# A change to a kernel

A Trainium2 kernel in raw Bass. Each change is traced through the code before it is run; then its result is given, and at the end why.

## The inputs

From the reference program:

~~~python
kernel_name = 'mk_sandwich_d1_jaxref_r8_7ae69b'
~~~

The reference program's inputs, by name, type and shape:

~~~text
L0_attn_x: float32 [2, 2048, 128]
L0_attn_qkv_w: float32 [128, 384]
L0_attn_qkv_b: float32 [384]
L0_attn_rq_w: float32 [128, 32]
L0_attn_rq_b: float32 [32]
L0_attn_rkv_w: float32 [128, 64]
L0_attn_rkv_b: float32 [64]
L0_attn_rout_w: float32 [32, 128]
L0_attn_rout_b: float32 [128]
L0_attn_out_w: float32 [128, 128]
L0_attn_out_b: float32 [128]
L0_attn_gl_w: float32 [8, 1]
L0_attn_gr_w: float32 [8, 1]
L0_ffn_W_router: float32 [128, 4]
L0_ffn_W1: float32 [4, 128, 512]
L0_ffn_b1: float32 [4, 512]
L0_ffn_Wo: float32 [512, 128]
L0_ffn_bo: float32 [128]
L0_ffn_ln_gamma: float32 [128]
L0_ffn_ln_beta: float32 [128]
~~~

## The kernel

This version passes the check below. Parts that the changes do not touch are left out, as marked.

~~~python
from contextlib import ExitStack
import concourse.bass as bass
from concourse import mybir
F32 = mybir.dt.float32
BF16 = mybir.dt.bfloat16
F32R = mybir.dt.float32r
ACT = mybir.ActivationFunctionType
ALU = mybir.AluOpType
AX = mybir.AxisListType
P = 128
B, S, D = 2, 2048, 128
T = B * S
NB = T // P
BB = S // P
H, HD = 16, 8
LH, LHD, LD = 4, 8, 32
NLAT = 64
LCH = S // NLAT
PC = P // LCH
E, I = 4, 512
IT = I // P
CH = 512
NCH = T // CH
CT = CH // P
RING = 8
# ... lines 26 to 33 stand in the diff
MROW = 96
KALL = MROW + 2
NEG = -float(2 ** 100)
SCALE = HD ** -0.5
VW = HD + 1
UN = H // 2
SELECTED = (0, 2, 3, 4, 6)
EPS = 1e-5
LN_EPS = 1e-12
class Step:
    def __init__(self, i, k, period, count):
        self.i, self.k, self.period, self.count = i, k, period, count
    def __add__(self, d):
        return Step(self.i, self.k + d, self.period, self.count)
    def __sub__(self, d):
        return self + (-d)
    def mod(self, m):
        return self.k % m
    def times(self, a, b=0):
        if isinstance(self.i, int):
            return a * (self.period * self.i + self.k) + b
        return self.i * (a * self.period) + (a * self.k + b)
    def over(self, m, a=1, b=0):
        whole = a * (self.k // m) + b
        return whole if isinstance(self.i, int) else self.i * (a * self.period // m) + whole
    @property
    def live(self):
        return not isinstance(self.i, int) or 0 <= self.period * self.i + self.k < self.count
LAG = 5
class Signal:
    def __init__(self, sem, owner, per=1):
        self.sem, self.owner, self.per, self.credit = sem, owner, per, LAG * per
    def after(self, step, k=None):
        k = self.per if k is None else k
        if isinstance(step.i, int) and step.times(1) >= step.count:
            step, k = Step(0, step.count - 1, step.period, step.count), self.per
        value = step.times(self.per, k + self.credit)
        return max(value, 0) if isinstance(value, int) else value
def stand(eng, passed):
    eng.sem_inc(passed, 1)
def keep_warm(nc, bank, filler, count):
    for _ in range(count):
        nc.tensor.matmul(bank, filler[:, 0:P], filler[:], start=True, stop=True)
def open_signals(eng, name, signals):
    for sig in signals:
        if sig.owner == name:
            eng.sem_inc(sig.sem, sig.credit)
class Held:
    def __init__(self, sb, sb_attend):
        self.of_ffn(sb)
        self.of_attend(sb_attend)
    def of_attend(self, sb):
        self.wout = sb("wout", [D, D])
# ... lines 87 to 106 stand in the diff
        self.wr = sb("wr", [D, E])
# ... lines 108 to 121 stand in the diff
        self.gamma = sb("gamma", [P, D])
        self.beta = sb("beta", [P, D])
class InputNorm:
    def __init__(self, nc, sb, sem, X, eps_col, mhalf):
        self.nc, self.X, self.eps_col, self.mhalf = nc, X, eps_col, mhalf
# ... lines 127 to 143 left out
    def deviations(self, pool, n):
# ... lines 145 to 149 left out
        self.nc.gpsimd.tensor_tensor(self.rstd[:, u], self.ve[:], self.mhalf[:], ALU.pow).then_inc(self.s_rs.sem, 1)
# ... lines 151 to 158 left out
def load_parts(sp, n, side, held, scratch, s_load):
    r = n.mod(RING)
    src, dst = bass.ds(n.times(P), LC * P), slice(r * P, (r + LC) * P)
    tile, order = ((held.qst, PARTS_Q), (held.kst, PARTS_K))[side]
    for row, part in enumerate(order):
# ... lines 164 to 174 stand in the diff
             c_ident, c_maskq, c_maskk, c_valid, c_heads, c_latrow, c_latcol, c_inpool, c_sel, c_third, c_prio, out):
    with ExitStack() as ctx:
        def sb(name, shape, dt=F32):
# ... lines 178 to 184 stand in the diff
        ident = sb("ident", [P, P])
        identb = sb("identb", [P, P], BF16)
        eps_col = sb("eps_col", [P, CT])
        eps12_col = sb("eps12_col", [P, CT])
# ... lines 189 to 224 stand in the diff
        def ps(name, shape, dt=F32):
            return ctx.enter_context(nc.psum_tensor(name, shape, dt))
        def sem(name):
            return ctx.enter_context(nc.semaphore(name))
        signals = []
# ... lines 230 to 236 stand in the diff
        wrout = sb("wrout", [LD, D])
        bq = sb("bq", [P, 1])
        bk = sb("bk", [P, 1])
        bv = sb("bv", [P, D])
        brq = sb("brq", [LD, 1])
        brk = sb("brk", [LD, 1])
        brv = sb("brv", [LD, 1])
        head_rows = sb("head_rows", [LD, LH])
        warm = sb("warm", [P, CT])
        stats = sb("stats", [P, 2, CT, 6])
        mv = sb("mv", [P, 2, CT, 2])
        var_eps = sb("var_eps", [P, 2, CT])
# ... lines 249 to 258 stand in the diff
        rvT = sb("rvT", [LD, B * NLAT])
        rv_bd = sb("rv_bd", [LD, B, LH, NLAT])
        psT = [ps(f"psT{u}", [P, CH]) for u in range(2)]
        psQ = ps("psQ", [P, CH])
        psK = ps("psK", [P, CH])
        psV = ps("psV", [P, CH])
        psR = ps("psR", [P, CH])
        psL = ps("psL", [P, CH])
        psW = ps("psW", [P, CH])
# ... lines 268 to 274 stand in the diff
        s_rstd = signal("s_rstd", "pool", 2)
        s_xn = signal("s_xn", "dve")
        s_xT = signal("s_xT", "pe")
# ... lines 278 to 286 left out
        s_vt = signal("s_vt", "dve")
# ... lines 288 to 291 left out
        s_clear_late = sem("s_clear_late")
        s_ones = sem("s_ones")
        s_prep = sem("s_prep")
        s_lat = sem("s_lat")
        s_latc = sem("s_latc")
# ... lines 297 to 313 left out
        def clear(eng, first, last, tiles=(), tokens=slice(0, RING * P), done=s_clear):
            for tile in tiles or (held.qst, held.kst):
                eng.memset(tile[:, first:last, tokens].bitcast(F32), 0.0).then_inc(done, 1)
        block = ctx.enter_context(nc.Block())
        @block.sync
        def _(sp):
            for u in range(2):
                sp.sem_inc(s_out[u], STORES)
            def load(c):
                u = c.mod(2)
                sp.dma_start(X[:, bass.ds(c.times(CT), CT), :],
                             x_dram[:, bass.ds(c.times(CT), CT), :]).then_inc(s_x[u], 16)
            for k in range(2):
                load(chunk(0, k))
            def store(c):
                u = c.mod(2)
                cols = bass.ds(c.times(CH), CH)
                for side, parts in enumerate((q_parts, k_parts)):
# ... lines 332 to 340 stand in the diff
            def emit(c):
                if (c + 4).live:
                    sp.wait_ge(s_stats.sem, s_stats.after(c + 2))
                    load(c + 4)
                if isinstance(c.i, int) and c.k < 0:
                    for dst, src in later[c.k + 2::2]:
                        sp.dma_start(dst, src).then_inc(s_later, 16)
                if c.live:
                    store(c)
                if isinstance(c.i, int) and c.k >= NCH - 4:
                    first_blocks(c.k - NCH + 4)
# ... lines 352 to 371 stand in the diff
            nc.vector.memset(filler[:], 1.0).then_inc(s_filler, 1)
# ... lines 373 to 379 stand in the diff
                u = c.mod(2)
                dve.wait_ge(s_x[u], c.over(2, 16, 16))
                dve.wait_ge(s_rstd.sem, s_rstd.after(c - 2))
                for t in range(CT):
                    nc.vector.bn_stats(stats[:, u, t, :], X[:, c.times(CT, t), :]).then_inc(s_stats.sem, 1)
# ... lines 385 to 388 left out
            def norm(c):
# ... lines 390 to 396 left out
            def evacuate(c):
                u = c.mod(2)
                for side, (bias, bank, ready) in enumerate(((bq, psQ, s_q), (bk, psK, s_k))):
                    dve.wait_ge(s_hi.sem, s_hi.after(c, side + 1))
                    dve.wait_ge(s_lo.sem, s_lo.after(c - 2, side + 1))
                    nc.vector.scalar_tensor_tensor(out=resid[:, u, side], in0=bank[:], scalar=bias[:, 0:1],
# ... lines 403 to 411 stand in the diff
                if (c + 2).live:
                    statistics(c + 2)
                if isinstance(c.i, int) and c.k == 0:
                    dve.wait_ge(s_w, all_weights)
                if c.live:
                    evacuate(c)
                if (c + 2).live:
                    norm(c + 2)
            schedule(dve, emit)
            nc.vector.tensor_copy(identb[:], ident[:]).then_inc(s_consts, 1)
            dve.wait_ge(s_pool.sem, s_pool.credit + NCH)
            nc.vector.tensor_scalar(pooled[:], psL[:, 2 * P:2 * P + B * NLAT], 1.0 / LCH, None, ALU.mult).then_inc(s_latc, 1)
            dve.wait_ge(s_later, 16 * len(later))
            dve.wait_ge(s_lat, 2)
            nc.vector.tensor_scalar(rkT[:], psL[0:LD, 0:B * NLAT], brk[:, 0:1], None,
                                    ALU.add).then_inc(s_latc, 1)
            nc.vector.tensor_scalar(rvT[:], psL[0:LD, P:P + B * NLAT], brv[:, 0:1], None,
                                    ALU.add).then_inc(s_latc, 1)
            dve.wait_ge(s_latc, 3)
            rows = head_rows[:].unsqueeze(2).broadcast_to([LD, LH, NLAT])
            def per_head(tile, b):
# ... lines 433 to 445 stand in the diff
            open_signals(pool, "pool", signals)
            pool.wait_ge(s_consts, 4)
            def deviations(c):
# ... lines 449 to 451 left out
                nc.gpsimd.tensor_tensor(var_eps[:, u], mv[:, u, :, 1], eps_col[:], ALU.add).then_inc(s_rstd.sem, 1)
                pool.wait_ge(s_rstd.sem, s_rstd.after(c, 1))
                nc.gpsimd.tensor_tensor(rstd[:, u], var_eps[:, u], mhalf[:], ALU.pow).then_inc(s_rstd.sem, 1)
            def low_parts(c):
                u = c.mod(2)
                for side in range(2):
                    pool.wait_ge(s_mid.sem, s_mid.after(c, side + 1))
# ... lines 459 to 461 left out
            def emit(c):
                if (c + 2).live:
                    deviations(c + 2)
                if c.live:
                    low_parts(c)
# ... lines 467 to 473 stand in the diff
                        clear(nc.gpsimd, *CLEARED[2], (tile,), slice(HALF, RING * P), s_clear_late)
            schedule(pool, emit)
        @block.scalar
        def _(act):
            open_signals(act, "act", signals)
            for dst, src in weights:
                act.dma_start(dst, src).then_inc(s_w, 16)
            act.wait_ge(s_consts, 3)
            nc.scalar.activation(warm[:], eps_col[:], ACT.Copy)
            act.wait_ge(s_w, all_weights)
            def transposed(c):
                u = c.mod(2)
                act.wait_ge(s_xT.sem, s_xT.after(c))
                nc.scalar.activation(xnT[:, u], psT[u][:], ACT.Copy).then_inc(s_xTc.sem, 1)
            def high_parts(c):
                u = c.mod(2)
                act.wait_ge(s_out[u], c.over(2, STORES, STORES))
# ... lines 491 to 494 left out
            def evacuate(c):
# ... lines 496 to 499 left out
                for side in range(2):
                    act.wait_ge(s_res.sem, s_res.after(c, side + 1))
                    nc.scalar.activation(split[:, u, side, 1], resid[:, u, side], ACT.Copy)\
                      .then_inc(s_mid.sem, 1)
            def emit(c):
                if c.live:
                    high_parts(c)
                if (c + 1).live:
                    transposed(c + 1)
                if c.live:
# ... lines 510 to 518 stand in the diff
            pe.wait_ge(s_filler, 1)
            keep_warm(nc, psW[:], filler, 35)
# ... lines 521 to 548 left out
            def emit(c):
                if c.live:
                    products(c)
                if (c + 1).live:
                    transpose(c + 1)
                if c.live:
                    more_products(c)
# ... lines 556 to 558 left out
            pe.wait_ge(s_latc, 1)
# ... lines 560 to 564 left out
            pe.wait_ge(s_latc, 3 + B)
            pe.wait_ge(s_rqs.sem, s_rqs.credit + NCH)
            for b in range(B):
                for g in range(2):
                    last = nc.tensor.matmul(psR[:, (2 * b + g) * D:(2 * b + g + 1) * D],
                                            rv_bd[:, b, 2 * g:2 * g + 2].rearrange("r h l -> r (h l)"),
# ... lines 571 to 577 stand in the diff
        def ps(name, shape, dt=F32):
            return ctx.enter_context(nc.psum_tensor(name, shape, dt))
        def sem(name):
            return ctx.enter_context(nc.semaphore(name))
        signals = []
        def signal(name, owner, per=1):
# ... lines 584 to 593 stand in the diff
        mrest = sb("mrest", [P, H])
        mT = sb("mT", [2 * H, 2, P], BF16)
        probs = sb("probs", [P, UN, 2 * 2 * P])
        pvs = sb("pvs", [P, 2, 4 * P])
        den = sb("den", [P, H])
# ... lines 599 to 622 left out
        psS = [ps(f"psS{u}", [P, 2, 2 * P]) for u in range(2)]
        psST = [ps(f"psST{u}", [P, 2, 2 * P]) for u in range(2)]
# ... lines 625 to 628 left out
        psLS = psA[:, 0:LH * NLAT]
# ... lines 630 to 632 left out
        psM = psB[0:2 * H, 3 * P:3 * P + P // 2].bitcast(BF16)
        s_consts = sem("s_consts2")
        s_pass_dve, s_pass_pe, s_pass_pool = sem("s_pass_dve2"), sem("s_pass_pe2"), sem("s_pass_pool2")
        s_mrow = [sem(f"s_mrow{u}") for u in range(2)]
# ... lines 637 to 643 stand in the diff
        s_max = signal("s_max", "dve", UN)
        s_neg = signal("s_neg", "pool", 3)
# ... lines 646 to 648 left out
        s_exp = signal("s_exp", "act", UN)
# ... lines 650 to 678 left out
        def step(i, k):
            return Step(i, k, RING, NB)
        def chunk(c):
            return Step(0, c, 2, NCH)
        def ring(n, count=1):
            return slice(n.mod(RING) * P, (n.mod(RING) + count) * P)
        FIRST, LAST = -2, NB + 2
        LOOP = 3
        W1_FROM = LOOP + (OCT - 1) * RING
        PREPARE = NB - 2
        def schedule(eng, emit):
            for s in range(FIRST, LAST + 1):
                emit(step(0, s))
# ... lines 692 to 716 stand in the diff
            open_signals(pe, "pe", signals)
            pe.wait_ge(s_consts, CONSTS)
            last_bank = psS[0][:].rearrange("p a k -> p (a k)")
            def scores(n, g):
                pe.wait_ge(s_max.sem, s_max.after(n, g + 1 - 2))
                bank = psS[g % 2]
                for a in range(2):
# ... lines 724 to 728 left out
                    else:
                        nc.tensor.matmul(bank[:, a, 0:P], q, kst[0:KPROD, h, ring(n - 1)], start=True, stop=True)
                        last = nc.tensor.matmul(bank[:, a, P:2 * P], q, kst[0:KPROD, h, ring(n)],
                                                start=True, stop=True)
                last.then_inc(s_S.sem, 1)
# ... lines 734 to 748 stand in the diff
                last.then_inc(s_ST.sem, 1)
            def values(n, G):
                pe.wait_ge(s_exp.sem, s_exp.after(n, 2 * G + 2))
                cleared = [k + 1 for k, unit in enumerate(SELECTED) if unit // 2 == G]
                if cleared:
# ... lines 754 to 767 stand in the diff
                    if (s + 2).live:
                        n = s + 2
                        if g == 0 and n.mod(LC) == 0:
                            pe.wait_ge(s_load[n.mod(RING) // LC], n.over(RING, 16 * LOADS, 16 * LOADS))
# ... lines 772 to 774 left out
                    if s.live:
                        if g == 0:
                            pe.wait_ge(s_mrow[s.mod(2)], s.over(2, 16, 16))
# ... lines 778 to 788 left out
                    if g == 2 and (s + 1).live:
# ... lines 790 to 792 left out
                        nc.tensor.transpose(psM, mparts[:, n.mod(2)].rearrange("p a h -> p (a h)"),
                                            identb[:]).then_inc(s_mT.sem, 1)
                    if g == 2 and (s - 1).live:
                        n = s - 1
                        pe.wait_ge(s_lpTc.sem, s_lpTc.after(n))
# ... lines 798 to 810 stand in the diff
                        nc.tensor.matmul(psLS, lat_row[:],
                                         window.unsqueeze(1).broadcast_to([PC, LH, NLAT]),
# ... lines 813 to 815 left out
                    if g == 3 and (s - 2).live:
# ... lines 817 to 822 left out
                        nc.tensor.transpose(psMix, mixed[:], ident[:]).then_inc(s_mixT.sem, 1)
# ... lines 824 to 842 left out
            keep_warm(nc, last_bank, filler, 11)
        @block.vector
        def _(dve):
            open_signals(dve, "dve", signals + norm.signals)
            nc.vector.memset(psPV[:], 0.0).then_inc(s_consts, 1)
# ... lines 848 to 863 stand in the diff
            def prepare(k):
                b1f, b1hi, b1mid, b1rest, b1rest2 = held.b1f, held.b1hi, held.b1mid, held.b1rest, held.b1rest2
                if k == 0:
                    dve.wait_ge(s_ffn, 16 * len(for_ffn))
# ... lines 868 to 893 left out
            def emit(s):
                for g, a in ((g, a) for g in range(UN) for a in range(2)):
# ... lines 896 to 958 left out
                    if (g, a) == (6, 0) and s.live:
# ... lines 960 to 962 left out
                        if s.mod(RING) == 0:
                            dve.wait_ge(s_lrs.sem, s_lrs.after(s))
                            nc.vector.tensor_scalar(lrs[:], lrs[:], valid[:, 1, bass.ds(s.over(RING), 1)],
                                                    None, ALU.mult).then_inc(s_lval, 1)
                    if (g, a) == (6, 1) and (s - 1).live:
                        n = s - 1
                        dve.wait_ge(s_gated.sem, s_gated.after(n))
                        nc.vector.tensor_reduce(z[:], gated[:], AX.X, ALU.add).then_inc(s_z.sem, 1)
# ... lines 971 to 978 left out
            schedule(dve, emit)
        @block.gpsimd
# ... lines 981 to 989 stand in the diff
                stand(pool, s_pass_pool)
                before, own = (probs[:, g].rearrange("p (a side q) -> p a side q", a=2, side=2)[:, :, side]
                               for side in range(2))
# ... lines 993 to 996 left out
            def emit(s):
# ... lines 998 to 1010 left out
                if (s - 3).live:
# ... lines 1012 to 1017 left out
                    nc.gpsimd.tensor_tensor(yrstd[:], yve[:], mhalf[:, 0:1], ALU.pow).then_inc(s_yrstd.sem, 1)
                if s.live:
                    select(s, SELECTED[0])
                if (s - 2).live:
# ... lines 1022 to 1029 left out
                    nc.gpsimd.tensor_tensor(gdiff[:].rearrange("p (h e) -> p h e", h=H),
                                            diff[:].rearrange("p (h e) -> p h e", h=H),
                                            gate[:, u].unsqueeze(2).broadcast_to([P, H, HD]),
                                            ALU.mult).then_inc(s_mix.sem, 1)
# ... lines 1034 to 1042 stand in the diff
                    select(s, SELECTED[3])
                if (s - 1).live:
                    n = s - 1
# ... lines 1046 to 1048 left out
                    nc.gpsimd.tensor_tensor(gated[:].rearrange("p h (a e) -> p a h e", a=2),
                                            both[:, n.mod(4)].rearrange("p a (h e) -> p a h e", h=H),
                                            glr[:].unsqueeze(2).broadcast_to([P, 2, H, HD]),
                                            ALU.mult).then_inc(s_gated.sem, 1)
# ... lines 1053 to 1057 left out
                if s.live:
                    pool.wait_ge(s_lrs.sem, s_lrs.after(s))
                    if s.mod(RING) == 0:
                        pool.wait_ge(s_lval, s.over(RING, 1, 1))
                    pool.wait_ge(s_lpT.sem, s_lpT.after(s - 1))
                    nc.gpsimd.tensor_tensor(lprob[:].rearrange("p (h l) -> p h l", h=LH), lexp[:],
                                            lrs[:].unsqueeze(2).broadcast_to([P, LH, NLAT]),
                                            ALU.mult).then_inc(s_lprob.sem, 1)
# ... lines 1066 to 1068 left out
        def _(act):
            open_signals(act, "act", signals)
            def emit(s):
                for g in range(UN):
                    if s.live:
                        act.wait_ge(s_ST.sem, s_ST.after(s, g + 1))
                        act.wait_ge(s_pv.sem, s_pv.after(s - 1, g // 2 + 1))
                        nc.scalar.activation(probs[:, g], psST[g % 2][:].rearrange("p a c -> p (a c)"), ACT.Exp,
                                             scale=SCALE).then_inc(s_exp.sem, 1)
                    if g == 0 and (s - 1).live:
                        n = s - 1
                        act.wait_ge(s_lpT.sem, s_lpT.after(n))
                        act.wait_ge(s_rem.sem, s_rem.after(n - 1))
                        nc.scalar.activation(lprobT[:].rearrange("p f q -> p (f q)"), psLP,
                                             ACT.Copy).then_inc(s_lpTc.sem, 1)
                    if g == 2 and (s + 1).live:
                        n = s + 1
                        act.wait_ge(s_mT.sem, s_mT.after(n))
                        nc.scalar.activation(mT[:, n.mod(2), :], psM, ACT.Copy).then_inc(s_mTc.sem, 1)
                    if g == 2 and (s - 1).live:
# ... lines 1089 to 1091 left out
                        nc.scalar.activation(pvs[:, n.mod(2)], psPV[:], ACT.Copy).then_inc(s_pvs.sem, 1)
# ... lines 1093 to 1117 left out
def ffn(nc, held, norm, ident, filler, eps_col, eps12_col, mhalf, X, out_dram):
    with ExitStack() as ctx:
        def sb(name, shape, dt=F32):
            return ctx.enter_context(nc.sbuf_tensor(name, shape, dt))
        def ps(name, shape, dt=F32):
            return ctx.enter_context(nc.psum_tensor(name, shape, dt))
        def sem(name):
            return ctx.enter_context(nc.semaphore(name))
# ... lines 1126 to 1129 left out
        wr, wo, b1p, sel, prio = held.wr, held.wo, held.b1p, held.sel, held.prio
# ... lines 1131 to 1159 left out
        psR = ps("fpsR", [P, CH])
# ... lines 1161 to 1165 left out
        s_out = [sem(f"s_store{u}") for u in range(2)]
# ... lines 1167 to 1186 left out
        s_rs3 = signal("s_rs3", "pool", 2)
        s_res = signal("s_fres", "dve", 2)
# ... lines 1189 to 1195 stand in the diff
        block = ctx.enter_context(nc.Block())
        @block.sync
        def _(sp):
            def emit(c):
                n = c - 2
                if n.live:
                    u = n.mod(2)
                    sp.wait_ge(s_res.sem, s_res.after(n))
                    sp.dma_start(out_dram[:, bass.ds(n.times(CT), CT), :], res[:, u]).then_inc(s_out[u], 16)
            for u in range(2):
                sp.sem_inc(s_out[u], 16)
            schedule(sp, emit)
            for u in range(2):
                sp.wait_ge(s_out[u], 16 + 16 * (NCH // 2))
        @block.tensor
        def _(pe):
# ... lines 1212 to 1230 left out
            def emit(c):
# ... lines 1232 to 1298 left out
        def _(dve):
# ... lines 1300 to 1332 left out
            def emit(c):
# ... lines 1334 to 1418 left out
        def _(pool):
# ... lines 1420 to 1425 left out
            def emit(c):
                if (c + 2).live and c.live:
                    norm.deviations(pool, c + 2)
                if (c + 1).live:
                    n = c + 1
                    u = n.mod(2)
                    pool.wait_ge(s_xf.sem, s_xf.after(n))
                    pool.wait_ge(s_y.sem, s_y.after(n - 2))
                    nc.gpsimd.tensor_tensor(XF[:, u], xf[:, u], bob[:].unsqueeze(1).broadcast_to([P, CT, D]),
                                            ALU.add).then_inc(s_XF.sem, 1)
                if (c - 2).live:
                    n = c - 2
                    pool.wait_ge(s_st3.sem, s_st3.after(n))
                    deviations(s_rs3, n, 1, mv3, eps_col, rstd3)
                if (c - 1).live:
                    n = c - 1
                    pool.wait_ge(s_st2.sem, s_st2.after(n))
                    deviations(s_rs2, n, 0, mv2, eps12_col, rstd2)
                if (c - 1).live and not last_chunk(c - 1):
                    n = c - 1
                    pool.wait_ge(s_y2.sem, s_y2.after(n))
                    nc.gpsimd.tensor_tensor(y3[:], y2[:], gamma[:].unsqueeze(1).broadcast_to([P, CT, D]),
                                            ALU.mult).then_inc(s_aff.sem, 1)
                    pool.wait_ge(s_aff.sem, s_aff.after(n, 1))
                    pool.wait_ge(s_res.sem, s_res.after(n - 2, 1))
                    nc.gpsimd.tensor_tensor(y4[:, n.mod(2)], y3[:], beta[:].unsqueeze(1).broadcast_to([P, CT, D]),
                                            ALU.add).then_inc(s_aff.sem, 1)
            schedule(pool, emit)
        @block.scalar
        def _(act):
# ... lines 1456 to 1461 left out
            def emit(c):
                n = c + 1
                if n.live:
                    u = n.mod(2)
                    act.wait_ge(s_xfT.sem, s_xfT.after(n))
                    act.wait_ge(s_xe.sem, s_xe.after(n - 2))
                    nc.scalar.activation(xfT[:, u], psT[:], ACT.Copy).then_inc(s_xfTc.sem, 1)
                    act.wait_ge(s_xfTc.sem, s_xfTc.after(n))
                    nc.scalar.activation(xfThi[:, u], xfT[:, u], ACT.Copy).then_inc(s_xfThi.sem, 1)
                if c.live:
                    gelu(c, 0)
                    gelu(c, 1)
                if n.live:
                    act.wait_ge(s_ohT.sem, s_ohT.after(n))
                    act.wait_ge(s_h.sem, s_h.after(n - 2))
                    nc.scalar.activation(onehotT[:, u], psO[0:3 * E, :], ACT.Copy).then_inc(s_ohTc.sem, 1)
                if c.live:
                    gelu(c, 2)
                    gelu(c, 3)
# ... lines 1481 to 1484 left out
def constants(np):
    i, j = np.arange(P)[:, None], np.arange(P)[None, :]
    own = np.where(j < i, 0.0, NEG)
    before = np.where((j >= i) & ~((i == 0) & (j == 0)), 0.0, NEG)
# ... lines 1489 to 1493 left out
    valid = np.ones((P, 2, OCT))
    for o in range(0, OCT, OCT // B):
        valid[0, 0, o] = 0
# ... lines 1497 to 1500 left out
    rows = np.arange(3 * E)
    sel = np.zeros((3 * E, E, P))
    sel[np.arange(E), np.arange(E)] = 1
    return {
# ... lines 1505 to 1514 left out
        "prio": np.tile(np.arange(E, 0, -1.0), (P, 1)),
# ... lines 1516 to 1533 left out
~~~

## The check

Each version is built for the chip and then run in the instruction-level simulator with its race detector on. The run must end, and the outputs must be finite and agree with the reference within bounds. A version can fail by a data race, a semaphore race, a deadlock, NaN or inf, wrong values, a read of memory that it has not written, or a refusal by the build. The simulator fills memory that was never written with NaN and refuses most reads of bytes that still belong to an earlier tile. The race detector takes semaphore waits and drains, with what follows from them, as order. Queue order serves between TensorE's matmuls and transposes, except in the row-tile case below; on another engine it does not order a compute instruction's write after an earlier compute instruction's read, whatever the distance. It also counts as data races, when nothing orders them, two engines on one PSUM bank and 32-partition quadrant, reads included; two matmuls from different row tiles of one tiling mode into one bank and quadrant; and two Pool instructions in which different Q7 cores both read or both write the same 16 partitions, the cores being counted from each operand's start partition. A wait on an engine's compute instruction covers its earlier compute instructions. Most reads of SBUF or PSUM bytes last written under another tensor's name are refused, padding included.

## Change 1, to the kernel above

~~~diff
--- before.py
+++ after.py
@@ -26,8 +26,8 @@
 OCT = NB // RING
 LATW = PC * (RING - 1) + NLAT
 LC = 2
-STORES = 16 * 4
-LOADS = 14
+STORES = 16 * 3
+LOADS = 13
 PARTS_Q = [0, 0, 0, 1, 1, 2]
 PARTS_K = [0, 1, 2, 0, 1, 0]
 KPROD = 68
@@ -87,20 +87,23 @@
         self.bout = sb("bout", [P, D])
         self.brout = sb("brout", [P, D])
         self.glr = sb("glr", [P, 2, HD])
-        self.maskq_tab = sb("maskq_tab", [P, OCT, 2 * P])
-        self.maskq = sb("maskq", [P, 2 * P])
-        self.maskq0 = sb("maskq0", [P, 2 * P])
-        self.maskk_f = sb("maskk_f", [P, OCT + 1, 2 * P])
-        self.maskk = sb("maskk", [P, OCT + 1, 2 * P], BF16)
+        self.maskq = sb("maskq", [P, 2, 2 * P])
+        self.maskk_f = sb("maskk_f", [P, 2 * P])
+        self.maskk = sb("maskk", [P, 2, P], BF16)
         self.valid = sb("valid", [P, 2, OCT])
         self.lat_row_f = sb("lat_row_f", [PC, P])
         self.lat_col_f = sb("lat_col_f", [PC, OCT, LATW])
         self.lat_row = sb("lat_row", [PC, P], BF16)
         self.lat_col = sb("lat_col", [PC, OCT, LATW], BF16)
-        self.w1 = sb("w1", [D, E, I])
+        early = sb("early", [P, 8 * CH])
+        self.split = early[:, 0:6 * CH].bitcast(BF16).rearrange("p (u s a t) -> p u s a t", u=2, s=2, a=3)
+        self.rqs = early[0:LD, 6 * CH:8 * CH].rearrange("p (u t) -> p u t", u=2)
+        self.w1 = early[:, 0:E * I].rearrange("p (e i) -> p e i", e=E)
+        self.sel_f = early[0:3 * E, E * I:E * I + E * P].rearrange("p (e q) -> p e q", e=E)
+        self.b1f = early[0:3 * E, E * I + E * P:E * I + E * P + I]
         self.qst = sb("qst", [P, H, RING * P], BF16)
         self.kst = sb("kst", [P, H, RING * P], BF16)
-        self.vst = sb("vst", [P, RING, H, VW])
+        self.vst = sb("vst", [P, NB, H, VW])
         self.rqT = sb("rqT", [LD, RING * P])
         self.ones = sb("ones", [2 * H, RING * P], BF16)
     def of_ffn(self, sb):
@@ -108,14 +111,12 @@
         self.w1hi = sb("w1hi", [D, E, I], F32R)
         self.w1lo = sb("w1lo", [D, E, I], F32R)
         self.wo = sb("wo", [P, IT, D])
-        self.b1f = sb("b1f", [3 * E, I])
         self.b1rest = sb("b1rest", [3 * E, I])
         self.b1rest2 = sb("b1rest2", [3 * E, I])
         self.b1hi = sb("b1hi", [3 * E, I], BF16)
         self.b1mid = sb("b1mid", [3 * E, I], BF16)
         self.b1p = sb("b1p", [3 * E, I], BF16)
         self.third = sb("third", [3 * E, 3])
-        self.sel_f = sb("sel_f", [3 * E, E, P])
         self.sel = sb("sel", [3 * E, E, P], BF16)
         self.prio = sb("prio", [P, E])
         self.bob = sb("bob", [P, D])
@@ -164,11 +165,9 @@
         sp.dma_start(tile[row * HD:(row + 1) * HD, :, dst],
                      scratch[side][part, :, src].rearrange("(h d) t -> d h t", d=HD)).then_inc(s_load[r // LC], 16)
 def load_rest(sp, n, held, scratch, s_load):
-    _, _, v_tok, rq_t = scratch
+    rq_t = scratch[2]
     r = n.mod(RING)
     src, dst = bass.ds(n.times(P), LC * P), slice(r * P, (r + LC) * P)
-    sp.dma_start(held.vst[:, r:r + LC].rearrange("p t h e -> p t (h e)"),
-                 v_tok[src, :].rearrange("(t p) n -> p t n", p=P)).then_inc(s_load[r // LC], 16)
     sp.dma_start(held.rqT[:, dst], rq_t[:, src]).then_inc(s_load[r // LC], 16)
 def sandwich(nc, x, qkv_w, qkv_b, rq_w, rq_b, rkv_w, rkv_b, rout_w, rout_b, out_w, out_b, gl_w, gr_w,
              W_router, W1, b1, Wo, bo, ln_gamma, ln_beta,
@@ -178,7 +177,6 @@
             return ctx.enter_context(nc.sbuf_tensor(name, shape, dt))
         q_parts = nc.dram_tensor("q_parts", [3, P, T], BF16, kind="Internal").ap()
         k_parts = nc.dram_tensor("k_parts", [3, P, T], BF16, kind="Internal").ap()
-        v_tok = nc.dram_tensor("v_tok", [T, H * VW], F32, kind="Internal").ap()
         rq_t = nc.dram_tensor("rq_t", [LD, T], F32, kind="Internal").ap()
         x_dram = x.rearrange("b (t p) d -> p (b t) d", p=P)
         out_dram = out.rearrange("b (t p) d -> p (b t) d", p=P)
@@ -189,36 +187,37 @@
         mhalf = sb("mhalf", [P, CT])
         filler = sb("filler", [P, CH], BF16)
         X = sb("X", [P, NB, D])
-        lat_k = sb("lat_k", [LD, OCT, LH * NLAT])
-        lat_v = sb("lat_v", [P, OCT, 2, D])
-        scratch = (q_parts, k_parts, v_tok, rq_t)
+        lat_k = sb("lat_k", [LD, B, LH * NLAT])
+        lat_v = sb("lat_v", [P, B, 2, D])
+        scratch = (q_parts, k_parts, rq_t)
         norm = InputNorm(nc, sb, lambda name: ctx.enter_context(nc.semaphore(name)), X, eps_col, mhalf)
         s_load = [ctx.enter_context(nc.semaphore(f"s_load{r}")) for r in range(RING // LC)]
+        s_out = [ctx.enter_context(nc.semaphore(f"s_out{u}")) for u in range(2)]
         until_attend = ctx.enter_context(ExitStack())
         held = Held(sb, lambda name, shape, dt=F32: until_attend.enter_context(nc.sbuf_tensor(name, shape, dt)))
         for_attend = [
-            (held.maskk_f[:], c_maskk), (held.lat_row_f[:], c_latrow), (held.lat_col_f[:], c_latcol),
-            (held.maskq_tab[:], c_maskq[:, 1:]), (held.maskq[:], c_maskq[:, 0]), (held.maskq0[:], c_maskq[:, 1]),
+            (held.maskk_f[:], c_maskk[:, 0]), (held.lat_row_f[:], c_latrow), (held.lat_col_f[:], c_latcol),
+            (held.maskq[:], c_maskq[:, 0:2]),
             (held.valid[:], c_valid), (held.wout[:], out_w), (held.bout[:], bcast_rows(out_b)),
             (held.brout[:], bcast_rows(rout_b)), (held.glr[:, 0], bcast_rows(gl_w.rearrange("d o -> (d o)"))),
             (held.glr[:, 1], bcast_rows(gr_w.rearrange("d o -> (d o)"))),
         ]
         for_ffn = [
             (held.b1f[0:E, :], b1), (held.b1f[E:2 * E, :], b1), (held.b1f[2 * E:3 * E, :], b1),
-            (held.third[:], c_third), (held.sel_f[:], c_sel), (held.prio[:], c_prio),
-            (held.wr[:], W_router), (held.w1[:], W1.rearrange("e d i -> d e i")),
+            (held.third[:], c_third), (held.sel_f, c_sel), (held.prio[:], c_prio),
+            (held.wr[:], W_router), (held.w1, W1.rearrange("e d i -> d e i")),
             (held.wo[:], Wo.rearrange("(j p) d -> p j d", p=P)), (held.bob[:], bcast_rows(bo)),
             (held.gamma[:], bcast_rows(ln_gamma)), (held.beta[:], bcast_rows(ln_beta)),
         ]
         project(nc, x_dram, qkv_w, qkv_b, rq_w, rq_b, rkv_w, rkv_b, rout_w, c_ident, c_inpool, c_heads, for_attend, held,
-                ident, identb, filler, eps_col, eps12_col, mhalf, X, lat_k, lat_v, scratch, s_load)
-        attend(nc, held, for_ffn, norm, ident, identb, filler, eps_col, mhalf, X, lat_k, lat_v, scratch, s_load)
+                ident, identb, filler, eps_col, eps12_col, mhalf, X, lat_k, lat_v, scratch, s_load, s_out)
+        attend(nc, held, for_ffn, norm, ident, identb, filler, eps_col, mhalf, X, lat_k, lat_v, scratch, s_load, s_out)
         until_attend.close()
         ffn(nc, held, norm, ident, filler, eps_col, eps12_col, mhalf, X, out_dram)
 def bcast_rows(ap):
     return ap.partition_broadcast(P)
 def project(nc, x_dram, qkv_w, qkv_b, rq_w, rq_b, rkv_w, rkv_b, rout_w, c_ident, c_inpool, c_heads, for_attend, held,
-            ident, identb, filler, eps_col, eps12_col, mhalf, X, lat_k, lat_v, scratch, s_load):
+            ident, identb, filler, eps_col, eps12_col, mhalf, X, lat_k, lat_v, scratch, s_load, s_out):
     with ExitStack() as ctx:
         def sb(name, shape, dt=F32):
             return ctx.enter_context(nc.sbuf_tensor(name, shape, dt))
@@ -230,7 +229,7 @@
         def signal(name, owner, per=1):
             signals.append(Signal(sem(name), owner, per))
             return signals[-1]
-        q_parts, k_parts, v_tok, rq_t = scratch
+        q_parts, k_parts, rq_t = scratch
         wqkv = sb("wqkv", [D, 3 * D])
         wrq = sb("wrq", [D, LD])
         wrkv = sb("wrkv", [D, 2 * LD])
@@ -249,10 +248,8 @@
         rstd = sb("rstd", [P, 2, CT])
         xn = sb("xn", [P, 2, CT, D])
         xnT = sb("xnT", [D, 2, CH])
-        split = sb("split", [P, 2, 2, 3, CH], BF16)
+        split, rqs = held.split, held.rqs
         resid = sb("resid", [P, 2, 2, CH])
-        vt = sb("vt", [P, 2, CT, H, VW])
-        rqs = sb("rqs", [LD, 2, CH])
         in_pool = sb("in_pool", [P, PC])
         pooled = sb("pooled", [D, B * NLAT])
         rkT = sb("rkT", [LD, B * NLAT])
@@ -268,7 +265,6 @@
         s_w = sem("s_w")
         s_filler = sem("s_filler")
         s_x = [sem(f"s_x{u}") for u in range(2)]
-        s_out = [sem(f"s_out{u}") for u in range(2)]
         s_consts = sem("s_consts")
         s_pass_dve, s_pass_sp = sem("s_pass_dve"), sem("s_pass_sp")
         s_stats = signal("s_stats", "dve", 2 * CT)
@@ -332,9 +328,6 @@
                     sp.wait_ge(s_lo.sem, s_lo.after(c, side + 1))
                     sp.dma_start(parts[:, :, cols].rearrange("a p t -> p a t"),
                                  split[:, u, side]).then_inc(s_out[u], 16)
-                sp.wait_ge(s_vt.sem, s_vt.after(c))
-                sp.dma_start(v_tok[cols, :].rearrange("(t p) n -> p t n", p=P),
-                             vt[:, u].rearrange("p t h e -> p t (h e)")).then_inc(s_out[u], 16)
                 sp.wait_ge(s_rqs.sem, s_rqs.after(c))
                 stand(sp, s_pass_sp)
                 sp.dma_start(rq_t[:, cols], rqs[:, u]).then_inc(s_out[u], 16)
@@ -352,20 +345,16 @@
             def first_blocks(k):
                 if k == 0:
                     sp.wait_ge(s_clear, 2 * len(CLEARED))
-                    for u in range(2):
-                        sp.wait_ge(s_out[u], STORES * 2)
+                    sp.wait_ge(s_out[0], STORES * 2)
+                    load_parts(sp, Step(0, 0, RING, NB), 0, held, scratch, s_load)
+                if k == 1:
+                    load_parts(sp, Step(0, 0, RING, NB), 1, held, scratch, s_load)
+                    load_rest(sp, Step(0, 0, RING, NB), held, scratch, s_load)
                 if k == 2:
-                    sp.wait_ge(s_clear_late, 2 + 1)
+                    sp.wait_ge(s_clear_late, 1 + 1)
                     sp.dma_start(held.kst[MROW:MROW + 2], held.ones[:]).then_inc(s_ones, 16)
-                if k % 2 == 0:
-                    load_parts(sp, Step(0, LC * (k // 2), RING, NB), 0, held, scratch, s_load)
-                else:
-                    load_parts(sp, Step(0, LC * (k // 2), RING, NB), 1, held, scratch, s_load)
-                    load_rest(sp, Step(0, LC * (k // 2), RING, NB), held, scratch, s_load)
             schedule(sp, emit)
             sp.wait_ge(s_ones, 16)
-            for u in range(2):
-                sp.wait_ge(s_out[u], STORES * (1 + NCH // 2))
         @block.vector
         def _(dve):
             open_signals(dve, "dve", signals)
@@ -373,7 +362,7 @@
             nc.vector.memset(eps_col[:], EPS).then_inc(s_consts, 1)
             nc.vector.memset(eps12_col[:], LN_EPS).then_inc(s_consts, 1)
             nc.vector.memset(mhalf[:], -0.5).then_inc(s_consts, 1)
-            nc.vector.memset(vt[:], 1.0).then_inc(s_consts, 1)
+            nc.vector.memset(held.vst[:, :, :, HD:VW], 1.0).then_inc(s_consts, 1)
             clear(nc.vector, *CLEARED[0])
             dve.wait_ge(s_consts, 4)
             def statistics(c):
@@ -403,9 +392,8 @@
                                                    in1=split[:, u, side, 0], op0=ALU.add,
                                                    op1=ALU.subtract).then_inc(s_res.sem, 1)
                 dve.wait_ge(s_v.sem, s_v.after(c))
-                dve.wait_ge(s_out[u], c.over(2, STORES, STORES))
                 nc.vector.tensor_tensor(
-                    vt[:, u, :, :, 0:HD], psV[:].rearrange("p (t h e) -> p t h e", t=CT, h=H),
+                    held.vst[:, c.times(CT):c.times(CT, CT), :, 0:HD], psV[:].rearrange("p (t h e) -> p t h e", t=CT, h=H),
                     bv[:].rearrange("p (h e) -> p h e", h=H).unsqueeze(1).broadcast_to([P, CT, H, HD]),
                     ALU.add).then_inc(s_vt.sem, 1)
             def emit(c):
@@ -433,13 +421,12 @@
                 return tile[:, b * NLAT:(b + 1) * NLAT].unsqueeze(1).broadcast_to([LD, LH, NLAT])
             for b in range(B):
                 nc.vector.tensor_tensor(rv_bd[:, b], per_head(rvT, b), rows, ALU.mult).then_inc(s_latc, 1)
-            for o in range(OCT):
-                nc.vector.tensor_tensor(lat_k[:, o].rearrange("r (h l) -> r h l", h=LH),
-                                        per_head(rkT, o * B // OCT), rows, ALU.mult).then_inc(s_latc, 1)
+            for b in range(B):
+                nc.vector.tensor_tensor(lat_k[:, b].rearrange("r (h l) -> r h l", h=LH),
+                                        per_head(rkT, b), rows, ALU.mult).then_inc(s_latc, 1)
             dve.wait_ge(s_lat, 3)
-            for o in range(OCT):
-                b = o * B // OCT
-                nc.vector.tensor_copy(lat_v[:, o], psR[:].rearrange("p (b g d) -> p b g d", b=B, g=2)[:, b])\
+            for b in range(B):
+                nc.vector.tensor_copy(lat_v[:, b], psR[:].rearrange("p (b g d) -> p b g d", b=B, g=2)[:, b])\
                   .then_inc(s_latc, 1)
         @block.gpsimd
         def _(pool):
@@ -467,7 +454,6 @@
                 if isinstance(c.i, int) and c.k == -1:
                     clear(nc.gpsimd, *CLEARED[2], tokens=slice(0, HALF))
                 if isinstance(c.i, int) and c.k == -2:
-                    nc.gpsimd.memset(held.vst[:, RING - 1], 0.0).then_inc(s_clear_late, 1)
                     nc.gpsimd.memset(held.ones[:], 1.0).then_inc(s_clear_late, 1)
                 for step, tile in ((NCH - 4, held.kst), (NCH - 3, held.qst)):
                     if isinstance(c.i, int) and c.k == step:
@@ -510,9 +496,9 @@
                     evacuate(c)
             schedule(act, emit)
             act.wait_ge(s_later, 16 * len(later))
-            for dst, src in ((held.maskk, held.maskk_f), (held.lat_row, held.lat_row_f),
-                             (held.lat_col, held.lat_col_f)):
-                nc.scalar.activation(dst[:], src[:], ACT.Copy).then_inc(s_prep, 1)
+            for dst, src in ((held.maskk[:].rearrange("p s q -> p (s q)"), held.maskk_f), (held.lat_row[:], held.lat_row_f),
+                             (held.lat_col[:], held.lat_col_f)):
+                nc.scalar.activation(dst, src[:], ACT.Copy).then_inc(s_prep, 1)
         @block.tensor
         def _(pe):
             open_signals(pe, "pe", signals)
@@ -571,7 +557,7 @@
                                             wrout[:], start=True, stop=True)
             last.then_inc(s_lat, 1)
             keep_warm(nc, psW[:], filler, 25)
-def attend(nc, held, for_ffn, norm, ident, identb, filler, eps_col, mhalf, X, lat_k, lat_v, scratch, s_load):
+def attend(nc, held, for_ffn, norm, ident, identb, filler, eps_col, mhalf, X, lat_k, lat_v, scratch, s_load, s_out):
     with ExitStack() as ctx:
         def sb(name, shape, dt=F32):
             return ctx.enter_context(nc.sbuf_tensor(name, shape, dt))
@@ -584,10 +570,10 @@
             signals.append(Signal(sem(name), owner, per))
             return signals[-1]
         wout, bout, brout, glr = held.wout, held.bout, held.brout, held.glr
-        maskq_tab, maskq, maskq0, maskk, valid = held.maskq_tab, held.maskq, held.maskq0, held.maskk, held.valid
+        maskq, maskk, valid = held.maskq, held.maskk, held.valid
         lat_row, lat_col = held.lat_row, held.lat_col
         qst, kst, vst, rqT = held.qst, held.kst, held.vst, held.rqT
-        added = sb("added", [P, H, 2 * P], BF16)
+        added = sb("added", [P, 4, 2 * P], BF16)
         rowmax = sb("rowmax", [P, 2, H])
         minus1 = sb("minus1", [P, H])
         mparts = sb("mparts", [P, 2, 2, H], BF16)
@@ -637,7 +623,6 @@
         s_b1 = sem("s_b1")
         s_w1hi = sem("s_w1hi")
         s_ffn = sem("s_ffn")
-        s_fill = sem("s_fill")
         s_first = sem("s_first")
         s_lval = sem("s_lval")
         s_S = signal("s_S", "pe", UN)
@@ -692,25 +677,30 @@
         block = ctx.enter_context(nc.Block())
         @block.sync
         def _(sp):
-            third = step(0, 2 * LC)
-            load_parts(sp, third, 0, held, scratch, s_load)
-            load_parts(sp, third, 1, held, scratch, s_load)
-            load_rest(sp, third, held, scratch, s_load)
+            def load(n):
+                c = n.k // CT
+                sp.wait_ge(s_out[c % 2], STORES * (2 + c // 2))
+                load_parts(sp, n, 0, held, scratch, s_load)
+                load_parts(sp, n, 1, held, scratch, s_load)
+                load_rest(sp, n, held, scratch, s_load)
+            load(step(0, LC))
             def emit(s):
                 n = s + 1
                 if n.live:
                     sp.wait_ge(s_mTc.sem, s_mTc.after(n))
                     sp.dma_start(qst[MROW:MROW + 2, :, ring(n)], mT[:, n.mod(2), :])\
                       .then_inc(s_mrow[n.mod(2)], 16)
-                if isinstance(s.i, int) and 0 <= s.k < LOOP:
+                if s.k == -1:
+                    load(step(0, 2 * LC))
+                if 0 <= s.k < LOOP:
+                    for u in range(2):
+                        sp.wait_ge(s_out[u], STORES * (1 + NCH // 2))
                     for dst, src in for_ffn[s.k::LOOP]:
                         sp.dma_start(dst, src).then_inc(s_ffn, 16)
                 n = s + 5
                 if n.mod(LC) == 0 and n.live and (s - 1).live:
                     sp.wait_ge(s_pv.sem, s_pv.after(s - 1))
-                    load_parts(sp, n, 0, held, scratch, s_load)
-                    load_parts(sp, n, 1, held, scratch, s_load)
-                    load_rest(sp, n, held, scratch, s_load)
+                    load(n)
             schedule(sp, emit)
         @block.tensor
         def _(pe):
@@ -734,15 +724,15 @@
             def scores_t(n, g):
                 pe.wait_ge(s_exp.sem, s_exp.after(n, g + 1 - 2))
                 bank = psST[g % 2]
-                masked = n.mod(RING) == 0 or g not in SELECTED
+                sides = (0, 1) if n.mod(BB) else (1,)
+                masked = sides == (1,) or g not in SELECTED
                 if masked:
-                    which = n.over(RING, 1, 1) if n.mod(RING) == 0 else 0
-                    nc.tensor.matmul(bank[:], identb[:],
-                                     maskk[:, which, :].unsqueeze(1).broadcast_to([P, 2, 2 * P]),
+                    nc.tensor.matmul(bank[:].rearrange("p a (s q) -> p a s q", s=2)[:, :, sides[0]:2], identb[:],
+                                     maskk[:, sides[0]:2].unsqueeze(1).broadcast_to([P, 2, len(sides), P]),
                                      start=True, stop=False)
                 for a in range(2):
                     h = 2 * g + a
-                    for side in range(2):
+                    for side in sides:
                         last = nc.tensor.matmul(bank[:, a, side * P:(side + 1) * P],
                                                 kst[0:KALL, h, ring(n - 1 + side)], qst[0:KALL, h, ring(n)],
                                                 start=not masked, stop=(not masked or (a == 1 and side == 1)))
@@ -754,14 +744,15 @@
                     pe.wait_ge(s_sel.sem, s_sel.after(n, cleared[-1]))
                 if G == 0:
                     pe.wait_ge(s_pvs.sem, s_pvs.after(n - 1))
-                for side in range(2):
+                sides = (0, 1) if n.mod(BB) else (1,)
+                for side in sides:
                     for t in range(4):
                         unit, a = 2 * G + t // 2, t % 2
                         last = nc.tensor.matmul(
                             psPV[32 * t:32 * t + VW, G * P:(G + 1) * P],
-                            vst[:, (n - 1 + side).mod(RING), 4 * G + t, :],
+                            vst[:, n.k - 1 + side, 4 * G + t, :],
                             probs[:, unit, (2 * a + side) * P:(2 * a + side + 1) * P],
-                            start=(side == 0), stop=(side == 1), skip_group_check=True)
+                            start=(side == sides[0]), stop=(side == 1), skip_group_check=True)
                 last.then_inc(s_pv.sem, 1)
             def emit(s):
                 for g in range(UN):
@@ -798,13 +789,13 @@
                         pe.wait_ge(s_y.sem, s_y.after(n - 2))
                         for f in range(2):
                             last = nc.tensor.matmul(psRem, lprobT[:, f, :],
-                                                    lat_v[:, n.over(RING), f, :],
+                                                    lat_v[:, n.k // BB, f, :],
                                                     start=(f == 0), stop=(f == 1))
                         last.then_inc(s_rem.sem, 1)
                     if g == 2 and s.live:
                         pe.wait_ge(s_lexp.sem, s_lexp.after(s - 1))
                         stand(pe, s_pass_pe)
-                        nc.tensor.matmul(psLS, rqT[:, ring(s)], lat_k[:, s.over(RING), :],
+                        nc.tensor.matmul(psLS, rqT[:, ring(s)], lat_k[:, s.k // BB, :],
                                          start=True, stop=False)
                         first = PC * (RING - 1 - s.mod(RING))
                         window = lat_col[:, s.over(RING), first:first + NLAT]
@@ -848,16 +839,14 @@
             nc.vector.memset(minus1[:], -1.0).then_inc(s_consts, 1)
             dve.wait_ge(s_consts, CONSTS)
             def maximum(n, g, a):
-                mask = maskq if n.mod(RING) else maskq0
+                mask = maskq[:, 0 if n.mod(BB) else 1]
                 if a == 0:
                     dve.wait_ge(s_S.sem, s_S.after(n, g + 1))
                     if g == 0:
                         dve.wait_ge(s_neg.sem, s_neg.after(n - 2))
-                        if n.mod(RING) == 0:
-                            dve.wait_ge(s_fill, n.over(RING, 1, 1))
                     stand(dve, s_pass_dve)
                 h = 2 * g + a
-                taken = nc.vector.tensor_tensor_reduce(added[:, h], psS[g % 2][:, a], mask[:], 1.0, NEG * 4,
+                taken = nc.vector.tensor_tensor_reduce(added[:, 2 * (g % 2) + a], psS[g % 2][:, a], mask, 1.0, NEG * 4,
                                                        ALU.add, ALU.max, rowmax[:, n.mod(2), h:h + 1])
                 if a == 1:
                     taken.then_inc(s_max.sem, 1)
@@ -981,9 +970,8 @@
         def _(pool):
             open_signals(pool, "pool", signals + norm.signals)
             pool.wait_ge(s_consts, CONSTS)
-            pool.sem_inc(s_fill, 1)
             def select(n, g):
-                if n.mod(RING) == 0:
+                if n.mod(BB) == 0:
                     pool.sem_inc(s_sel.sem, 1)
                     return
                 pool.wait_ge(s_exp.sem, s_exp.after(n, g + 1))
@@ -1034,9 +1022,6 @@
                     pool.wait_ge(s_mix.sem, s_mix.after(n, 2))
                     pool.wait_ge(s_mixT.sem, s_mixT.after(n - 1))
                     nc.gpsimd.tensor_tensor(mixed[:], gdiff[:], rem, ALU.add).then_inc(s_mix.sem, 1)
-                if (s + 3).mod(RING) == 0 and (s + 3).live:
-                    nc.gpsimd.tensor_copy(maskq0[:], maskq_tab[:, (s + 3).over(RING), :])\
-                      .then_inc(s_fill, 1)
                 if s.live:
                     select(s, SELECTED[1])
                     select(s, SELECTED[2])
@@ -1189,7 +1174,12 @@
         def step(i, k):
             return Step(i, k, 2, NCH)
         def schedule(eng, emit):
-            for c in range(-1, NCH + 2):
+            for c in range(-1, 2):
+                emit(step(0, c))
+            with eng.Fori(0, (NCH - 4) // 2) as i:
+                for k in range(2, 4):
+                    emit(step(i, k))
+            for c in range(NCH - 2, NCH + 2):
                 emit(step(0, c))
         def last_chunk(n):
             return isinstance(n.i, int) and n.k == NCH - 1
~~~

### Trace

1. Hunks in order.
- `STORES` 64→48, `LOADS` 14→13.
- `Held`: smaller masks; new `early` [P, 4096] holding `split`, `rqs`, `w1`, `sel_f`, `b1f`; `vst` grows from `RING` to `NB` blocks.
- `load_rest`, `sandwich`: `v_tok` removed; `lat_k`, `lat_v` per batch; `s_out` shared with `attend`; constant DMA lists changed.
- `project`: `vt` removed, DVE writes `vst`; `first_blocks` loads block 0 only; final `s_out` waits removed; one `s_clear_late` increment fewer.
- `attend`: `added` has 4 slots; `load(n)` waits on `s_out`; `s_fill` removed; block-start case moves from `RING` to `BB`.
- `ffn`: `schedule` gains a `Fori`.

2. Counts. `store` keeps two part stores and the `rq_t` store: 48. A load is 6 + 6 + 1 = 13 DMAs. `s_clear_late` gets `ones` plus two late clears, 3 in all, formerly 4. The wait drops from 3 to 2. The increments come from Pool in the order `ones`, `kst` (step NCH−4), `qst`, so 2 covers `ones` and the `kst` clear, which the DMA into `kst[96:98]` needs.

3. `s_out` values. `s_out[u]` starts at 48; each chunk of parity u adds 48. `first_blocks(0)` runs at c=4, after `store(4)` is issued, and waits for `s_out[0]` ≥ 96. Can chunk 2's or 4's completions fill 96? `store(2)` waits on `s_lo` of chunk 2, downstream of `high_parts`, which waits `s_out[u]` ≥ `c.over(2, STORES, STORES)` = 96 for c=2. So store 2 is issued only after store 0 landed. Block 0 loads tokens 0..255, in chunk 0. Closed by that chain.

4. `load(n)` in `attend`: n=2 gives c=0, 96; n=4 gives c=1, `s_out[1]` ≥ 96; n=16 gives c=4, 48·4 = 192 (initial plus chunks 0, 2, 4); n=30 gives c=7, 48·5 = 240, the final value. All are reachable, since SP issued the stores earlier on its own queue. SP order: load 2, load 4 at s=−1, load 6 at s=1. PE needs block 2 at s=0 (`scores(s+2)`) and block 4 at s=2. The s=−1 step first waits on `s_mTc` of block 0, which needs only the load of blocks 0–1. No cycle. The slot target is 16·13 = 208 per round.

5. Do loads 2 and 4 follow the late clears? Block 4 starts at token 512, possibly inside `slice(HALF, RING*P)` of `qst`; the passing version loaded block 4 at the start of `attend`, so the block end already ordered it. Loads now occur at that point or later, and block 2 moved behind the block end as well.

6. `early` layout, in fp32 columns. `split`: 0..3072, as bf16 6144 = 2·2·3·512. `rqs`: 3072..4096 on 32 partitions. `w1`: 0..2048; `sel_f`: 2048..2560; `b1f`: 2560..3072. These three are disjoint and overlay `split`. Their DMAs follow `sp.wait_ge(s_out[u], STORES * (1 + NCH // 2))` = 240 on both semaphores, so all stores reading `split` are complete, and each store waited on `s_lo`. All views share the name `early`. It is freed at `until_attend.close()`; `w1` was already an attend-lifetime tile, and `prepare` reads `b1f` in `attend`. The reader of `sel_f` is left out; `ffn` prints `held.sel`, not `sel_f`.

7. `vst`. The memset of column 8 over all 32 blocks is the fourth DVE increment on `s_consts`, before `dve.wait_ge(s_consts, 4)`. `evacuate` writes blocks 4c..4c+4, columns 0:8: `c.times(CT, CT)` for c=7 is 32. No slot is reused, so the removed `s_out` wait guards nothing. `values` reads `n.k - 1 + side`: n=0 has side 1 only, index 0; n=16 index 16; n=31 indices 30, 31. All written.

8. `scores_t` at n=0 and 16: the mask matmul writes columns `a`, side 1 with `start=True`; the score matmuls add onto the same columns. The Trainium skill, "PSUM — Partial Sum Buffer", states that such a matmul clears bits, not data, and a strided output sets bits only on its columns; the accumulation is right. Side 0 is not written. Yet ACT reads the whole bank: `nc.scalar.activation(probs[:, g], psST[g % 2][:].rearrange("p a c -> p (a c)"), ACT.Exp`.

9. Who wrote side 0 of `psST[0]` before the read at s=0, g=0? `psST` is a tensor allocated in `attend`. Formerly the mask matmul wrote `bank[:]` whole at n=0. Now columns 0:128 and 256:384 are untouched under that name at n=0. The printed warm-up targets `last_bank`, a view of `psS[0]`, and the printed memset covers `psPV` only. The banks were last written in `project` under names such as `psQ`, `psK`, or never. The check refuses such a read. Lines 848 to 863 show only the `minus1` memset before the `CONSTS` wait, and the diff adds no clearing of `psST`. Lines 778 to 788, 625 to 628 and 630 to 632 are left out. On the printed lines the first `Exp` reads bytes not written as `psST0`.

10. At n=16 side 0 holds block 15's scores, finite and unused, as `values` skips side 0 and `select` only increments. Only n=0 is exposed.

11. `maximum`: `added` slot 2·(g%2)+a is rewritten two units later on DVE, write after write with no reader printed. Before the write at g, DVE waits for `s_S` g+1; PE issued `scores(n, g)` after `s_max.after(n, g + 1 - 2)`, the increment of unit g−2 at a=1, which covers a=0 too. Ordered through PE. `maskq[:, 1]` equals the old initial `maskq0`; masks at n=8 and 24 now take entry 0, and the constant table is left out.

12. `lat_k`, `lat_v` index `n.k // 16`, 0 or 1. The `s_latc` waits printed (1, 3, 3+B) precede the shortened loops.

13. `ffn` loop: i=0,1 with k=2,3 gives c=2..5; the tail runs 6..9; prologue −1..1. Every `c+2` in the loop is ≤ 7 and `c−2` ≥ 0, so `live` holds. `last_chunk` falls in the tail. The `emit` bodies of tensor and vector are left out, so their tolerance of a register index cannot be traced; a build refusal there stays possible.

14. Space per partition: `vst` +13,824 B; `early` 16,384 B replaces `w1` 8,192, `split` 12,288, `rqs` 4,096, `sel_f`, `b1f` 4,096; masks, `vt`, `lat_*` and `added` shrink. Net use falls.

15. Weighing. The semaphore counts, the `early` overlay and `vst` close on printed lines. The read of unwritten side-0 columns of `psST` at block 0 occurs on every schedule and is met early in `attend`. A refusal from the `Fori` rests on unseen lines. The forecast is a refused read of memory not written under its name.

Verdict before the run: it reads memory that it has not written, or goes out of bounds (chance of passing: 20 in 100).

### Result

The version read memory that it had not written, or went out of bounds.

~~~text
RuntimeError: Attempt to read data for psum tensor psST0 (id: 11) accessed memory that's potentially conflicting with
  - psQ (line 225, 
~~~

## Trying a fix

Step 9 already found this: psST0 in the message is the `psST[0]` whose side 0 block 0 leaves unwritten, and psQ is the `project` bank named there. Line 225 belongs to psQ; the message is cut after it. `psST[1]` has the same gap.

~~~diff
--- before.py
+++ after.py
@@ -836,4 +836,6 @@
         def _(dve):
             open_signals(dve, "dve", signals + norm.signals)
+            for u in range(2):
+                nc.vector.memset(psST[u][:], 0.0)
             nc.vector.memset(psPV[:], 0.0).then_inc(s_consts, 1)
             nc.vector.memset(minus1[:], -1.0).then_inc(s_consts, 1)
~~~

Both banks are written whole under their own names before the `psPV` memset, whose increment PE's `CONSTS` wait covers, so no count changes. `Exp` then reads zeros on side 0 at block 0, and `values` skips them. The matmuls onto side 1 keep their `start=True` mask. No space is added. The remaining risk is a second fault hidden later, above all in the `ffn` loop, whose bodies are mostly left out. Chance of passing: 77 in 100.

The patched version passed the check.

The run confirms that clearing both `psST` banks closes the refused read, and that no second fault shows in the simulator; the patched version was not run on a chip. It cures the fault that the check reports: side 0 holds defined zeros before PE passes its `CONSTS` wait, and the change stays whole. The value of `CONSTS` is in a left-out line, so that this wait counts the `psPV` memset rests on the pass. The patch adds two DVE memsets at the start of `attend`. The forecast's `ffn` doubt rested on left-out bodies and did not come true.

## Why change 1 failed

The check's rule decides: most reads of bytes last written under another tensor's name are refused, this `Exp`'s among them, whether or not the values are used later. Before the change, the mask matmul wrote all of `bank[:]` whenever `n.mod(RING) == 0`, so block 0 filled both banks ahead of the same `Exp`.

On a chip (not run), the stale values would land only in side 0 of `probs`. At these blocks `values` skips side 0 and `select` returns before touching `probs`, and the next block's `Exp` overwrites all columns. On the printed lines only the checker objects.

The trace in hindsight. Steps 8 and 9 decided it, and they hold. Step 9 left open which earlier tensor owned the bytes, and relied on left-out lines not clearing `psST`; the refusal settles both. Step 10's limit to block 0 agrees with the patched version, which clears the banks once, before the first block. Step 1 is wrong that `first_blocks` loads block 0 only: a load takes `LC` = 2 blocks, here 0 and 1, as steps 3 and 4 count it, and the forecast does not turn on it. The `Fori` doubt of step 13 is settled: the build accepted it, and the patched version keeps it, along with the `early` overlay, the `s_out` counts and the four-slot `added`.

To carry over. When a change narrows what an instruction writes into a tile, in PSUM or SBUF, check that every reader of that tile is narrowed in the same case, or that the other bytes were written before under the tile's own name. The tile's first use matters most, because its memory may still hold an earlier tensor's bytes.
